# A change to a kernel

A Trainium2 kernel in raw Bass for eight cores. Each change is traced through the code before it is run; then its result is given, and at the end why.

## The inputs

From the reference program:

~~~python
kernel_name = 'mk_sandwich_d1_jaxref_1024_ee0b01'
def setup_inputs(seed: int = 0):
    np.random.seed(seed)
    _w = jnp.asarray
    def _L0_attn_setup():
        import jax, jax.numpy as jnp
        import numpy as np
        DIM = 1024
        def _circ_conv(x, key):
            D = x.shape[-1]
            return jnp.fft.irfft(jnp.fft.rfft(x, axis=-1) * jnp.fft.rfft(key), n=D, axis=-1)
        def _circ_corr(x, key):
            D = x.shape[-1]
            return jnp.fft.irfft(jnp.fft.rfft(x, axis=-1) * jnp.conj(jnp.fft.rfft(key)), n=D, axis=-1)
        key = jax.random.key(seed)
        k0, k1, k2 = jax.random.split(key, 3)
        B, T, D = (4, 2048, DIM)
        x = jax.random.normal(k0, (B, T, D), dtype=jnp.float32)
        bind_key = jax.random.normal(k1, (D,), dtype=jnp.float32) * 0.02
        unbind_key = jax.random.normal(k2, (D,), dtype=jnp.float32) * 0.02
        gate = jnp.ones((1,), dtype=jnp.float32)
        decay = jnp.asarray(0.9, dtype=jnp.float32)
        return {'x': x, 'bind_key': bind_key, 'unbind_key': unbind_key, 'gate': gate, 'decay': decay}
    _L0_attn_in = _L0_attn_setup()
    def _L0_ffn_setup():
        import jax, jax.numpy as jnp
        import numpy as np
        DIM = 1024
        HIDDEN = 3072
        SCALE = 1.0 / 127.0
        def _dequant(w_int, dtype):
            return w_int.astype(dtype) * jnp.asarray(SCALE, dtype)
        key = jax.random.key(seed)
        k_x, k_g, k_u, k_d = jax.random.split(key, 4)
        x = jax.random.normal(k_x, (4, 2048, DIM), dtype=jnp.float32)
        w_gate = jax.random.randint(k_g, (HIDDEN, DIM), -127, 128, dtype=jnp.int32)
        w_up = jax.random.randint(k_u, (HIDDEN, DIM), -127, 128, dtype=jnp.int32)
        w_down = jax.random.randint(k_d, (DIM, HIDDEN), -127, 128, dtype=jnp.int32)
        return {'x': x, 'w_gate': w_gate, 'w_up': w_up, 'w_down': w_down}
    _L0_ffn_in = _L0_ffn_setup()
    _d = {
        "L0_attn_x": _L0_attn_in["x"],
        "L0_attn_bind_key": _L0_attn_in["bind_key"],
        "L0_attn_unbind_key": _L0_attn_in["unbind_key"],
        "L0_attn_gate": _L0_attn_in["gate"],
        "L0_attn_decay": _L0_attn_in["decay"],
        "L0_ffn_w_gate": _L0_ffn_in["w_gate"],
        "L0_ffn_w_up": _L0_ffn_in["w_up"],
        "L0_ffn_w_down": _L0_ffn_in["w_down"],
    }
    _x0 = _d["L0_attn_x"]
    _d["L0_attn_x"] = jax.random.normal(jax.random.fold_in(jax.random.key(seed), 1), (8, 2048, 1024), dtype=_x0.dtype)
    del _x0
    return _d
~~~

## The kernel

This version passes the check below. Parts that the changes do not touch are left out, as marked.

~~~python
import itertools
import numpy as np
from contextlib import ExitStack
import concourse.bass as bass
import concourse.mybir as mybir
from concourse.bass_utils import run_bass_kernel_spmd
F32 = mybir.dt.float32
F16 = mybir.dt.float16
BF16 = mybir.dt.bfloat16
I32 = mybir.dt.int32
AF = mybir.ActivationFunctionType
ALU = mybir.AluOpType
TN = 16
ND = 8
NH = 24
NSLOT = 4
EPS = 1e-5
INV_D = 1.0 / 1024.0
INV127 = 1.0 / 127.0
UPS = INV127 * INV127
SLOTS = [(e, c) for c in range(2) for e in range(NSLOT)] + [(e, c) for e in range(NSLOT, 16) for c in range(2)]
UP_END = {e: max(n for n, (f, c) in enumerate(SLOTS) if f == e) for e in range(16)}
SCAN = {16 + 24 * (ch - 2) + d: (ch, d) for ch in (2, 3) for d in range(ND)}
RETR = {25 + 24 * (t // 4 - 2) + 4 * (t % 4) - (t == 15): t for t in range(8, 16)}
X1 = {s + 2: t for s, t in RETR.items()}
LN2 = {s + 3: t for s, t in RETR.items()}
STAT = {16 + 2 * i: 12 + i for i in range(4)}
XHAT = {24 + 4 * i: 12 + i for i in range(4)}
FOLD = {26 + 4 * i: 12 + i for i in range(4)}
TSUM = {41 + 2 * i: i for i in range(4)}
X2 = {s + 4: t for s, t in RETR.items() if t < 14}
TURN = {s + 7 + (t == 12): t for s, t in RETR.items() if t < 14}
X2T2 = {s + 8: t for s, t in RETR.items() if t < 13}
ORD_OUT = [tuple(t for j in range(4) for t in (8 * hf + 4 + j, 8 * hf + j)) for hf in range(2)]
class Sig:
    def __init__(self, sem, step, at, counting):
        self.sem, self.step, self.at, self.n, self.counting = sem, step, at, 0, counting
    def up(self, *item):
        self.n += self.step
        self.at[item] = self.n
        return self.sem, self.step
    def __getitem__(self, item):
        item = item if isinstance(item, tuple) else (item,)
        return self.sem, self.at.get(item, self.step) if self.counting else self.at[item]
def build_nc():
    at = {}
    program(at, True)
    return program(at, False)
def wslot(e):
    return e % 4 if e < 12 else e % 3
def wprev(e):
    return max((f for f in range(e) if wslot(f) == wslot(e)), default=None)
def program(at, counting):
    nc = bass.Bass("TRN2", target_bir_lowering=False)
    xin = nc.dram_tensor("xin", [TN, 128, 1024], F32, kind="ExternalInput")
    hki = nc.dram_tensor("hki", [128, 789], F32, kind="ExternalInput")
    csti = nc.dram_tensor("csti", [128, 256], F16, kind="ExternalInput")
    csei = nc.dram_tensor("csei", [128, 384], F16, kind="ExternalInput")
    cspi = nc.dram_tensor("cspi", [128, 512], F16, kind="ExternalInput")
    idni = nc.dram_tensor("idni", [128, 128], F16, kind="ExternalInput")
    scai = nc.dram_tensor("scai", [128, 2], F32, kind="ExternalInput")
    wgu = nc.dram_tensor("wgu", [NH, 128, 2048], I32, kind="ExternalInput")
    wdt = nc.dram_tensor("wdt", [128, NH * 1024], I32, kind="ExternalInput")
    xsp = nc.dram_tensor("xsp", [TN, 128, 1024], F32)
    out = nc.dram_tensor("out", [TN, 128, 1024], F32, kind="ExternalOutput")
    es = ExitStack()
    def sig(name, step=1):
        return Sig(es.enter_context(nc.semaphore("s_" + name)), step, at.setdefault(name, {}), counting)
    def dsig(name):
        return sig(name, 16)
    top = [16512]
    def sbuf(name, cols, dt, nbytes, off=None):
        if off is None:
            off = top[0]
            top[0] += (nbytes + 31) // 32 * 32
        return nc.alloc_sbuf_tensor_at(name, [128, cols], dt, offset=off), off
    X, XOFF = [], []
# ... lines 78 to 83 left out
    HOFF = [h0 + 2048 * e for e in range(NH)]
    WD, WDOFF = sbuf("wd", NH * 1024, F16, NH * 2048)
    WGU, WOFF = [], []
# ... lines 87 to 90 left out
    V, VOFF = [], []
# ... lines 92 to 96 left out
    SIL = [sbuf(f"sil{i}", 512, F16, 1024)[0] for i in range(2)]
    G, GOFF = sbuf("g", 1408, BF16, 2816)
    PW, _ = sbuf("pw", 512, F32, 2048)
    L, _ = sbuf("l", 512, F16, 1024)
    IDN, _ = sbuf("idn", 128, F16, 256)
    STA, _ = sbuf("sta", 12 * 8, F32, 48 * 8)
    MV, _ = sbuf("mv", 2 * TN, F32, 8 * TN)
# ... lines 104 to 106 left out
    Z, NHF, ONCE, HG = col("z", 1), col("nhf", 1), col("once", 1), col("hg", 1)
# ... lines 108 to 110 left out
    MA, TA, MB, TB, GF = col("ma"), col("ta"), col("mb"), col("tb"), col("gf")
    assert top[0] <= 229368, top[0]
    LF, _ = sbuf("lf", 512, F32, 2048, HOFF[0])
    CST, _ = sbuf("cst", 256, F16, 512, HOFF[1])
    CSE, _ = sbuf("cse", 384, F16, 768, HOFF[1] + 512)
    HKF, _ = sbuf("hkf", 789, F32, 3156, HOFF[2])
    WARM, _ = sbuf("warm", 512, BF16, 1024, HOFF[5])
    HK, _ = sbuf("hk", 789, BF16, 1578, HOFF[8])
    CSP, _ = sbuf("csp", 512, F16, 1024, HOFF[9])
    WGU.append(sbuf("wgu3", 2048, F16, 4096, HOFF[12])[0])
    XH = [[sbuf(f"xh{c}_{i}", 1024, F16, 2048, HOFF[b + i])[0] for i in range(4)] for c, b in enumerate((20, 12, 20, 20))]
    ZT = [sbuf(f"zt{c}", 4096, BF16, 8192, HOFF[b])[0] for c, b in enumerate((16, 8, 16, 16))]
    XT = [sbuf(f"xt{i}", 1024, F16, 2048, HOFF[14 + i])[0] for i in range(2)]
    G32, _ = sbuf("g32", 1024, F32, 4096, WDOFF + 5 * 8192)
    GP, _ = sbuf("gp", 896, BF16, 1792, WDOFF + 5 * 8192 + 4096)
    GM, _ = sbuf("gm", 896, BF16, 1792, WDOFF + 5 * 8192 + 4096 + 1792)
    G2, _ = sbuf("g2", 1024, F32, 4096, WDOFF + 4 * 8192)
    JNK = [sbuf(f"jnk{i}", 1024, BF16, 2048, HOFF[6 + i])[0] for i in range(2)]
# ... lines 129 to 132 left out
    WP = [[sbuf(f"wp{i}{j}", 2048, F16, 4096, o)[0] for j, o in enumerate(oo)]
          for i, oo in enumerate(((XOFF[0], XOFF[1]), (XOFF[2], XOFF[3]), (XOFF[7], HOFF[22])))]
    WPH, _ = sbuf("wph", 8192, F16, 16384, HOFF[16])
    WS = [[sbuf(f"ws{i}{j}", 1536, F16, 3072, XOFF[4] + 6144 * i + 3072 * j)[0] for j in range(2)] for i in range(2)]
    HALL1, _ = sbuf("hall1", 22 * 1024, F16, 22 * 2048, HOFF[0])
    HTOP, _ = sbuf("htop", 2 * 1024, F16, 2 * 2048, XOFF[2])
    WA = [[sbuf(f"wa{k}{j}", 2048, F16, 4096, o)[0] for j, o in enumerate(oo)]
          for k, oo in ((8, (WDOFF + 4 * 8192, WDOFF + 4 * 8192 + 4096)), (9, (HOFF[20], WOFF[1])),
                        (10, (XOFF[7], HOFF[22])), (11, (WOFF[2], WOFF[0])))]
    TA_ = [sbuf(f"ta{i}", 2048, F16, 4096, XOFF[i])[0] for i in range(4)]
    TS = (dict(zip((5, 6, 7, 4), ((TA_[0], 512, 0), (TA_[1], 512, 0), (TA_[2], 512, 0), (TA_[3], 512, 0)))),
# ... lines 144 to 146 left out
    SILP = SIL + [sbuf(f"silp{i}", 512, F16, 1024, VOFF[1] + 2048 + 1024 * i)[0] for i in range(2)]
# ... lines 148 to 151 left out
    SH = [[sbuf(f"sh{i}{j}", 1536, F16, 3072, o)[0] for j, o in enumerate(oo)]
          for i, oo in enumerate(((XOFF[7], XOFF[6] + 1024, WOFF[2]), (XOFF[0], XOFF[0] + 3072, XOFF[3]),
                                  (XOFF[4], XOFF[4] + 3072, XOFF[4] + 6144)))]
    XR = [None] * TN
    for t, o in zip(ORD_OUT[0][0:4] + ORD_OUT[1], XOFF[0:4] + XOFF[8:12] + WOFF + [XOFF[7]]):
        XR[t] = sbuf(f"xr{t}", 1024, F32, 4096, o)[0]
    HR = [sbuf(f"hr{i}", 4096, F32, 16384, HOFF[8 * i])[0] for i in range(3)]
    HRP = {6: (0, 0), 2: (1, 256), 7: (1, 0), 3: (2, 256)}
    ps = lambda n, cols, dt: es.enter_context(nc.psum_tensor(n, [128, cols], dt))
    PA, PB, PC = ps("pa", 1024, F32), ps("pb", 1024, F32), ps("pc", 1024, F32)
    PS = ps("psc", 512, F32)
    PT = ps("pt", 1024, F16)
    SR = [PA[:, 0:512], PA[:, 512:1024], PS[:], PC[:, 0:512], PC[:, 512:1024]]
    RP = [PB, PC]
# ... lines 166 to 175 left out
    gate_done, up_done, block_done, down_done, prod_done = (sig(n) for n in ("gate", "up", "block", "down", "prod"))
    v_const, bn_done, stat_done, zt_v, s8_done, v_half = (sig(n) for n in ("vconst", "bn", "stat", "ztv", "s8", "vhalf"))
    v_done, x1_done, x2t_v, folded, fold_strip = (sig(n) for n in ("v", "x1", "x2tv", "fold", "gfold"))
    h_done, token_sum, part_done, fin_done = (sig(n) for n in ("h", "tsum", "part", "fin"))
# ... lines 180 to 184 left out
    def zt0(d):
        return zt_v[0, d] if d in (0, 3, 4) else zt_a[0, d]
    def wcol(hf, k, j, col, n):
        if (hf, k) == (1, 2):
            o = 1024 * (4 * j + col // 512) + col % 512
            return WPH[:, o:o + n]
        return (WP[k % 3] if hf else WA[k - 8])[j][:, col:col + n]
    PAIRS = ((8, 9, 10, 11), tuple(range(12)))
    PAIR_BANKS, pair_free, DB, db_free = [{}, {}], {}, [], {}
    ring = ["pc", "pc1", "ps", "pa0", "pa1", "pb0", "pb1"]
    last = {"pc": v_done[15, 1], "pc1": v_done[15, 1], "ps": zt_v[3, 5], "pa0": silu_done[30], "pa1": h_done[30],
            "pb0": silu_done[31], "pb1": h_done[31]}
    for hf in range(2):
# ... lines 198 to 213 left out
    BK = {"pa0": PA[:, 0:512], "pa1": PA[:, 512:1024], "pb0": PB[:, 0:512], "pb1": PB[:, 512:1024],
          "pc": PC[:, 0:512], "pc1": PC[:, 512:1024], "ps": PS[:]}
    GU = ((PA, "pa0", "pa1"), (PB, "pb0", "pb1"))
# ... lines 217 to 219 left out
    def x2_buf(t):
        return X2S2[t % 2] if t >= 8 else X2S1 if t % 2 else X2S
    def hcol(hf, f, col, n):
        ten, f = (HTOP, f - 22) if hf and f >= 22 else ((HALL, HALL1)[hf], f)
        return ten[:, 1024 * f + col:1024 * f + col + n]
    def x2n(c, d, i=None):
        if i is None:
            return X2N[:].rearrange("p (i c d t) -> p i c d t", c=2, d=ND, t=128)[:, :, c, d, :]
        o = 2048 * i + 1024 * c + 128 * d
        return X2N[:, o:o + 512].rearrange("p (d t) -> p d t", d=4)
    def tw(p, q):
        if p in (1, 2, 3, 7):
            row, c = {1: (0, 0), 2: (1, 0), 3: (1, 512), 7: (0, 512)}[p]
            return WD[:].rearrange("p (k r c) -> p k r c", r=2, c=1024)[:, 4 * q:4 * q + 4, row, c:c + 512]
        ten, o = (TW1, 2048 * q) if p == 5 else (TW2[q], 0) if p == 6 else (TW4, 2048 * q)
        return ten[:, o:o + 2048].rearrange("p (k c) -> p k c", c=512)
    def xr(t, lo=0, hi=1024):
        if t in HRP:
            i, o = HRP[t]
            return HR[i][:].rearrange("p (b c) -> p b c", c=512)[:, :, o:o + 128]
        return XR[t][:, lo:hi]
    def dram3(t, ap):
        return ap[t, :, :].rearrange("p (b c) -> p b c", c=128) if t in HRP else ap[t, :, :]
    def tensor_program(e):
        free = {}
        def scan_group(ch, d, bank, wait):
            if wait:
                e.wait_ge(*wait)
            for sg in range(4):
                i = e.matmul(bank[:, 128 * sg:512], XH[ch][sg][:, 128 * d:128 * d + 128], L[:, 0:512 - 128 * sg],
                             start=(sg == 0), stop=(sg == 3), skip_group_check=True)
            i.then_inc(*scanned.up(ch, d))
        def key_products(fc):
            if fc == 0:
                e.wait_ge(*v_const["hk"])
            for a in range(ND):
                i = e.matmul(PC[:, 512 * fc:512 * fc + 512], HK[:, 135 * fc + a:135 * fc + a + 128],
                             HK[:, 270 + a:270 + a + 512], start=(a == 0), stop=(a == ND - 1))
            i.then_inc(*key_done.up(fc))
        def scan_first():
            e.wait_ge(*v_const["l"])
            e.wait_ge(*xh_a[0])
            e.wait_ge(*xh_p[0])
            for d in range(ND):
                i = e.matmul(PA[:, 128 * d:128 * d + 128], XH[0][0][:, 128 * d:128 * d + 128], L[:, 0:128],
                             start=True, stop=True)
            i.then_inc(*zf_done.up())
        def scan_next(d, wait, first=False):
            if wait:
                e.wait_ge(*wait)
            if first:
                e.wait_ge(*a_const["l2"])
            for sg in range(4):
                if first and sg:
                    for w in ((xh_p[1],), (xh_a[2],), (xh_a[3], xh_p[3]))[sg - 1]:
                        e.wait_ge(*w)
                lo, off = (0, 128) if sg == 0 else (128 * sg - 128, 0)
                i = e.matmul(SR[d % 5][:, lo:384], XH[0][sg][:, 128 * d:128 * d + 128], L[:, off:off + 384 - lo],
                             start=(sg == 0), stop=(sg == 3), skip_group_check=True)
            i.then_inc(*scanned.up(0, d))
        def retrieve(t, fc, wait=None):
            pair = RP[t % 2]
            ch, j = t // 4, t % 4
            if wait:
                e.wait_ge(*wait)
            for a in range(ND):
                if fc == 0 and t == 0 and a in (0, 4):
                    e.wait_ge(*(zt_v["first"] if a == 0 else zt_a["first"]))
                if fc == 0 and t == 1:
                    e.wait_ge(*zt0(a))
                if fc == 0 and t == 5 and a in (0, 3, 5):
                    e.wait_ge(*zt_v[1, a])
                off = (512 * fc - 128 * a) % 1024
                i = e.matmul(pair[:, 512 * fc:512 * fc + 512], ZT[ch][:, 512 * a + 128 * j:512 * a + 128 * j + 128],
                             G[:, off:off + 512], start=(a == 0), stop=(a == ND - 1))
            i.then_inc(*retrieved.up(t, fc))
        def retrieve_folded(t):
            ch, j = t // 4, t % 4
            e.wait_ge(*(v_done[t - 1, 1] if t % 4 else zt_v[ch, 7]))
            if t == 8:
                e.wait_ge(*fold_strip["gp"])
                e.wait_ge(*fold_strip["gm"])
            for a in range(ND):
                g, off, lo = (GP, 384 - 128 * a, 0) if a < 4 else (GM, 896 - 128 * a, 512)
                i = e.matmul(PC[:, lo:lo + 512], ZT[ch][:, 512 * a + 128 * j:512 * a + 128 * j + 128],
                             g[:, off:off + 512], start=(a % 4 == 0), stop=(a % 4 == 3))
            i.then_inc(*retrieved.up(t, 1))
        def turn(t, *waits):
            e.wait_ge(*x2_done[t])
            for w in waits:
                e.wait_ge(*w)
            for d in range(ND):
                i = e.transpose(PT[:, 128 * d:128 * d + 128], x2_buf(t)[:, 128 * d:128 * d + 128], IDN[:])
            i.then_inc(*turned.up(t))
        def gate_up(n, half):
            f, c = SLOTS[n]
            ten, k0, k1 = GU[n % 2]
            if half == 0 and (c == 0 or n >= 8):
                e.wait_ge(*w_in[wslot(f)][f])
            if n == 0 and half == 0:
                e.wait_ge(*x2t_a[0])
                e.wait_ge(*x2t_v[3])
            if n == 4 and half == 0:
                e.wait_ge(*x2t_v[6])
                e.wait_ge(*x2t_a[7])
            if n >= 2:
                e.wait_ge(*(h_done[n - 2] if half else silu_done[n - 2]))
            else:
                e.wait_ge(*((zt_v[1, 6] if half == 0 else zt_v[1, 7]) if n == 0 else v_done[6]))
            for d in range(ND):
                i = e.matmul(ten[:, 512 * half:512 * half + 512], WGU[wslot(f)][:, 1024 * half + 128 * d:1024 * half + 128 * d + 128],
                             X2T[:, 1024 * d + 512 * c:1024 * d + 512 * c + 512], start=(d == 0), stop=(d == ND - 1))
            i.then_inc(*(up_done if half else gate_done).up(n))
        e.wait_ge(*v_const["warm"])
        for _ in range(28):
            e.matmul(PB[:, 0:512], WARM[:, 0:128], WARM[:], start=True, stop=True)
        key_products(0)
        scan_first()
        key_products(1)
        e.wait_ge(*v_const["gr"])
        e.wait_ge(*a_const["g", 1])
        retrieve(0, 0)
        retrieve(0, 1)
        scan_next(0, zt_v["first"], first=True)
        scan_next(2, None)
        scan_next(1, zt_a["first"])
        scan_next(5, zt0(0))
        scan_next(7, zt0(2))
        scan_next(3, v_const["g32"])
        scan_next(4, None)
        scan_next(6, zt0(1))
        retrieve(1, 0, zt0(4))
        retrieve(1, 1)
        retrieve(2, 0, v_done[0])
        retrieve(2, 1)
        for w in (xh_a[4], xh_p[5], xh_a[6], xh_a[7]):
            e.wait_ge(*w)
        scan_group(1, 2, SR[2], zt0(7))
        scan_group(1, 0, SR[0], zt0(5))
        scan_group(1, 1, SR[1], zt0(6))
        retrieve(3, 0, v_done[1])
        retrieve(3, 1)
        scan_group(1, 5, SR[2], zt_v[1, 2])
        scan_group(1, 3, SR[0], zt_v[1, 0])
        scan_group(1, 4, SR[1], zt_v[1, 1])
        turn(0, idn_in[0])
        scan_group(1, 6, SR[0], zt_v[1, 3])
        scan_group(1, 7, SR[1], zt_v[1, 4])
        retrieve(5, 0, v_done[3])
        retrieve(5, 1)
# ... lines 370 to 389 left out
        SB = (PC[:, 0:512], PC[:, 512:1024], PS)
        for s in range(16, 64):
            gate_up(s // 2, s % 2)
            if s in SCAN:
                ch, d = SCAN[s]
                if d == 0:
# ... lines 396 to 398 left out
                    else:
                        for w in (v_done[11, 1], folded[15]):
                            e.wait_ge(*w)
                scan_group(ch, d, SB[d % 3], zt_v[ch, d - 3] if d >= 3 else zt_v[1, 5] if ch == 2 else zt_v[2, 5])
            if s in RETR:
                retrieve_folded(RETR[s])
            if s in TURN:
                turn(TURN[s], x2t_a[TURN[s] - 1])
        def block(hf, k, m, p, key, first, last):
            S = WS[k % 2][m]
            raw = {1: (0, 0), 2: (0, 512), 4: (1, 512), 7: (1, 0)}.get(p)
            col = {5: 0, 6: 512, 3: 1024}.get(p)
            def moving(d):
                if hf and p in (1, 2, 3, 5):
                    r, c = {1: (0, 0), 2: (1, 0), 3: (1, 1), 5: (0, 1)}[p]
                    return x2n(c, 4 * r + d)
                ten, step, at = {1: (X2T, 1024, 0), 2: (X2T, 1024, 4096), 3: (X2T, 1024, 4608)}.get(p) or TS[hf][p]
                return ten[:, step * d + at:step * d + at + 512]
            for d in range(4):
                w = S[:, col + 128 * d:col + 128 * d + 128] if raw is None else wcol(hf, k, raw[0], 1024 * m + raw[1] + 128 * d, 128)
                i = e.matmul(BK[key], w, moving(d), start=(first and d == 0), stop=(last and d == 3), skip_group_check=True)
            i.then_inc(*block_done.up(hf, k, m, p))
        def pair(hf, k):
# ... lines 422 to 435 left out
            block(hf, k, 0, 2, a0, False, True)
            if hf == 0 and k in (9, 10):
                turn(5 + k, x2t_a[4 + k])
            e.wait_ge(*weight_sum[hf, k, 1, 4])
# ... lines 440 to 462 left out
        def product(hf, j, p, key, first, last, lo=0, hi=512, ks=range(NH // 2)):
            for k in ks:
                if p in (5, 6, 3):
                    w = SH[hf * (1 + j % 2)][(5, 6, 3).index(p)][:, 128 * k:128 * k + 128]
                else:
                    row, c = {1: (0, 0), 2: (1, 0), 4: (1, 512), 7: (0, 512)}[p]
                    w = hcol(hf, 2 * k + row, c + 128 * j, 128)
                if j < 2 and p == 1 and k == NH // 2 - 1:
                    e.wait_ge(*part_done[hf, 11, "h", 0])
                if hf == 0 and j == 0 and p in (1, 2) and k % 2 == 0:
                    e.wait_ge(*wd_in[k // 2][0])
                i = e.matmul(BK[key][:, 0:256] if lo else BK[key][:, 0:hi], w, tw(p, k // 4)[:, k % 4, lo:hi],
                             start=(first and k == 0), stop=(last and k == NH // 2 - 1), skip_group_check=True)
            if ks[-1] == NH // 2 - 1:
                i.then_inc(*prod_done.up(hf, j, p, lo))
        def p1(hf, j, ks=range(12)):
            if j == 0:
                e.wait_ge(*part_done[hf, 10, "h", 2])
            e.wait_ge(*db_free[hf, j, "a"])
            product(hf, j, 1, DB[hf][j]["a"], True, False, ks=ks)
        def p2(hf, j, ks=range(12)):
            if j == 0:
                e.wait_ge(*part_done[hf, 11, "h", 3])
            e.wait_ge(*down_copy[hf, j, "p1"])
            product(hf, j, 2, DB[hf][j]["a"], False, True, ks=ks)
        def p5(hf, j):
            if (hf, j) == (0, 0):
                e.wait_ge(*down_sum[5, 2])
            e.wait_ge(*h_sum[hf, j, 1, 1])
            e.wait_ge(*db_free[hf, j, "c"])
            product(hf, j, 5, DB[hf][j]["c"], True, False)
        def p6(hf, j):
            if (hf, j) == (0, 0):
                e.wait_ge(*down_sum[6, 2])
            e.wait_ge(*h_sum[hf, j, 1, 2])
            e.wait_ge(*down_copy[hf, j, "p1"])
            product(hf, j, 6, DB[hf][j]["b"], False, False)
        def p7(hf, j):
            if (hf, j) == (0, 0):
                e.wait_ge(*down_sum[7, 2])
            e.wait_ge(*h_sum[hf, j, 1, 3])
            e.wait_ge(*down_copy[hf, j, "u2"])
            product(hf, j, 7, DB[hf][j]["b"], False, False)
        def p4(hf, j):
            if (hf, j) == (0, 0):
                e.wait_ge(*down_sum[4, 2])
            e.wait_ge(*down_copy[hf, j, "u3"])
            product(hf, j, 4, DB[hf][j]["b"], False, True)
        def p3(hf, j):
            e.wait_ge(*h_sum[hf, j, 1, 4])
            e.wait_ge(*c_done[hf, j, "c", 1 if (hf, j) == (1, 3) else 0])
            if (hf, j) == (1, 3):
                product(hf, j, 3, DB[hf][j]["c"], False, True, 0, 256)
                product(hf, j, 3, DB[hf][j]["d"], False, True, 256, 512)
            else:
                product(hf, j, 3, DB[hf][j]["c"], False, True)
        def down(hf):
            half = range(6), range(6, 12)
            p1(hf, 0); p1(hf, 1); p2(hf, 0); p5(hf, 0); p6(hf, 0); p2(hf, 1, half[0]); p7(hf, 0); p2(hf, 1, half[1]); p4(hf, 0); p3(hf, 0)
            p5(hf, 1); p6(hf, 1); p1(hf, 2); p7(hf, 1); p2(hf, 2); p4(hf, 1); p3(hf, 1)
            p5(hf, 2); p6(hf, 2); p1(hf, 3, half[0]); p7(hf, 2); p1(hf, 3, half[1]); p4(hf, 2); p3(hf, 2)
            p5(hf, 3); p6(hf, 3); p2(hf, 3, half[0]); p7(hf, 3); p2(hf, 3, half[1]); p4(hf, 3); p3(hf, 3)
        free.update(pc=v_done[15, 1], pc1=v_done[15, 1], ps=zt_v[3, 5],
                    pa0=silu_done[30], pa1=h_done[30], pb0=silu_done[31], pb1=h_done[31])
        for k in PAIRS[0]:
# ... lines 528 to 533 left out
    def vector_program(e):
        def stats(t):
            e.wait_ge(*x_in[t][0])
            s = STA[:, 12 * (t % 8):12 * (t % 8) + 12]
            e.bn_stats(s[:, 0:6], X[t][:, 0:512])
            e.bn_stats(s[:, 6:12], X[t][:, 512:1024]).then_inc(*bn_done.up(t))
            e.wait_ge(*bn_done[t])
            e.bn_aggr(MV[:, 2 * t:2 * t + 2], s).then_inc(*stat_done.up(t))
        def next_out(d):
            e.wait_ge(*scanned[0, d])
            e.tensor_copy(ZT[0][:, 512 * d + 128:512 * d + 512], SR[d % 5][:, 0:384]).then_inc(*zt_v.up(0, d))
        def v_add(t):
            e.wait_ge(*retrieved[t, 1])
            e.wait_ge(*rows["nb1", t])
            if t >= 2:
                e.wait_ge(*x1_done[t - 2])
            e.scalar_tensor_tensor(V[t % 2][:], X[t][:], R1[:, t:t + 1], RP[t % 2][:], ALU.mult, ALU.add,
                                   accum_out=SV[:, t:t + 1]).then_inc(*v_done.up(t))
        def x1_add(t):
            e.wait_ge(*rows["r2", t])
            e.scalar_tensor_tensor(X[t][:], V[t % 2][:], R2[:, t:t + 1], X[t][:], ALU.mult, ALU.add,
                                   accum_out=SX[:, t:t + 1]).then_inc(*x1_done.up(t))
        def scan_out(ch, d, bank):
            e.wait_ge(*scanned[ch, d])
            e.scalar_tensor_tensor(ZT[ch][:, 512 * d:512 * d + 512], PW[:], S8[:, d:d + 1], bank[:],
                                   ALU.mult, ALU.add).then_inc(*zt_v.up(ch, d))
        def last_token(ch):
            e.tensor_copy(S8[:].rearrange("p (d o) -> p d o", o=1),
                          ZT[ch][:].rearrange("p (d t) -> p d t", d=ND)[:, :, 511:512]).then_inc(*s8_done.up(ch))
        def x2t_out(t):
            e.wait_ge(*turned[t])
            e.tensor_copy(x2t3[:, :, 128 * t:128 * t + 128], pt3).then_inc(*x2t_v.up(t))
        def fold(t):
            e.wait_ge(*(xh_a if t == 9 else xh_p)[t])
            dst, src = XH[t // 4][t % 4], XT[t % 2]
            e.tensor_tensor(dst[:, 0:512], src[:, 0:512], src[:, 512:1024], ALU.add)
            e.tensor_tensor(dst[:, 512:1024], src[:, 0:512], src[:, 512:1024], ALU.subtract).then_inc(*folded.up(t))
        def h_out(n):
            f, c = SLOTS[n]
            e.wait_ge(*silu_done[n])
            e.wait_ge(*up_done[n])
            e.scalar_tensor_tensor(hcol(0, f, 512 * c, 512), SIL[n % 2][:], UPS, GU[n % 2][0][:, 512:1024],
                                   ALU.mult, ALU.mult).then_inc(*h_done.up(n))
        def strip_fold():
            e.wait_ge(*v_const["g32"])
            e.tensor_tensor(G2[:, 0:512], G32[:, 0:512], G32[:, 512:1024], ALU.add).then_inc(*fold_strip.up("sum"))
            e.tensor_tensor(G2[:, 512:1024], G32[:, 0:512], G32[:, 512:1024], ALU.subtract).then_inc(*fold_strip.up("diff"))
            e.wait_ge(*a_const["gp"])
            e.tensor_copy(GP[:, 0:384], GP[:, 512:896]).then_inc(*fold_strip.up("gp"))
            e.wait_ge(*a_const["gm"])
            e.tensor_scalar(GM[:, 0:384], GM[:, 512:896], -1.0, None, ALU.mult).then_inc(*fold_strip.up("gm"))
        def v_folded(t):
            v, r1 = V[t % 2], R1[:, t:t + 1]
            e.wait_ge(*x1_done[t - 2])
            e.wait_ge(*retrieved[t, 1])
            e.wait_ge(*rows["nb1", t])
            for i, lo in enumerate((0, 512)):
                e.scalar_tensor_tensor(v[:, lo:lo + 512], X[t][:, lo:lo + 512], r1, PC[:, 0:512],
                                       ALU.mult, ALU.add).then_inc(*v_half.up(t, i))
            for i, (lo, s, acc) in enumerate(((0, 1.0, SV), (512, -1.0, SW))):
                e.wait_ge(*v_half[t, i])
                e.scalar_tensor_tensor(v[:, lo:lo + 512], PC[:, 512:1024], s, v[:, lo:lo + 512], ALU.mult, ALU.add,
                                       accum_out=acc[:, t:t + 1]).then_inc(*v_done.up(t, i))
        def token_sums(hf, i, last=False):
            def blk(r, c):
                return x2n(c, 4 * r, i) if hf else x2t3[:, 4 * r:4 * r + 4, 512 * c + 128 * i:512 * c + 128 * i + 128]
            def tv(p):
                if hf == 1 and p == 5:
                    return blk(0, 1)
                return TS[hf][p][0][:].rearrange("p (d t) -> p d t", d=4)[:, :, 128 * i:128 * i + 128]
            if last:
                e.tensor_tensor(tv(4), blk(1, 0), tv(6), ALU.subtract).then_inc(*token_sum.up(hf, i, 4))
                return
            e.tensor_tensor(tv(7), blk(1, 1), blk(0, 1), ALU.subtract).then_inc(*token_sum.up(hf, i, 1))
            e.wait_ge(*token_sum[hf, i, 1])
            e.tensor_tensor(tv(5), blk(0, 1), blk(0, 0), ALU.subtract).then_inc(*token_sum.up(hf, i, 2))
            e.wait_ge(*token_sum[hf, i, 2])
            e.tensor_tensor(tv(6), blk(1, 1), tv(5), ALU.subtract).then_inc(*token_sum.up(hf, i, 3))
            e.wait_ge(*token_sum[hf, i, 3])
            if hf == 0:
                e.tensor_tensor(tv(4), blk(1, 0), tv(6), ALU.subtract).then_inc(*token_sum.up(hf, i, 4))
        e.memset(WARM[:], 0.0).then_inc(*v_const.up("warm"))
        e.memset(Z[:], 0.0).then_inc(*v_const.up("z"))
        stats(0)
        e.wait_ge(*hk_in[0])
        e.tensor_copy(HK[:], HKF[:]).then_inc(*v_const.up("hk"))
        e.wait_ge(*a_const["lf"])
        e.tensor_tensor(L[:, 0:128], LF[:, 0:128], CST[:, 128:256], ALU.mult).then_inc(*v_const.up("l"))
        stats(1)
        e.wait_ge(*zf_done[()])
        e.tensor_copy(zt3[:, 0:4, 0:128], PA[:].rearrange("p (d t) -> p d t", d=ND)[:, 0:4, :]).then_inc(*zt_v.up("first"))
        e.wait_ge(*a_const["g", 0])
        e.tensor_copy(G[:, 1024:1408], G[:, 0:384]).then_inc(*v_const.up("gr"))
        stats(2)
        stats(3)
        e.wait_ge(*a_const["g", 1])
        e.tensor_copy(G32[:], PC[:]).then_inc(*v_const.up("g32"))
        stats(4)
        stats(5)
        next_out(0)
        stats(7)
        next_out(3)
        next_out(4)
        stats(6)
        e.wait_ge(*zt_a[0, 7])
        e.wait_ge(*zt_v[0, 4])
        last_token(0)
        v_add(0)
        stats(8)
        v_add(1)
        x1_add(0)
        v_add(2)
        x1_add(1)
        e.wait_ge(*a_const["pw"])
        e.wait_ge(*s8_done[0])
        scan_out(1, 1, SR[1]); scan_out(1, 2, SR[2]); scan_out(1, 0, SR[0])
        v_add(3)
        scan_out(1, 4, SR[1]); scan_out(1, 3, SR[0])
        x1_add(2)
        scan_out(1, 6, SR[0]); scan_out(1, 7, SR[1]); scan_out(1, 5, SR[2])
        e.wait_ge(*zt_v[1, 5])
        last_token(1)
        e.wait_ge(*s8_done[1])
        e.tensor_tensor(S8B[:, 0:4], S8[:, 0:4], S8[:, 4:8], ALU.add).then_inc(*s8_done.up("sum"))
        e.tensor_tensor(S8B[:, 4:8], S8[:, 0:4], S8[:, 4:8], ALU.subtract).then_inc(*s8_done.up("diff"))
        e.wait_ge(*s8_done["diff"])
        e.tensor_copy(S8[:], S8B[:]).then_inc(*s8_done.up("folded"))
        x1_add(3)
        x2t_out(1)
        v_add(5)
        stats(10)
        v_add(4)
        x1_add(5)
        x2t_out(2)
        x1_add(4)
        x2t_out(3)
        v_add(6)
        v_add(7)
        stats(11)
        stats(9)
        x1_add(6)
        x1_add(7)
        x2t_out(4)
        h_out(0)
        x2t_out(5)
        x2t_out(6)
        h_out(1); h_out(2); h_out(3)
        strip_fold()
        h_out(4)
        fold(11)
        h_out(5)
        fold(8)
        h_out(6)
        fold(9)
        h_out(7)
        fold(10)
        SB = (PC[:, 0:512], PC[:, 512:1024], PS)
        for s in range(16, 64):
            if s % 2:
                h_out(s // 2)
            if s in SCAN:
                ch, d = SCAN[s]
                if d == 0:
                    e.wait_ge(*s8_done["folded" if ch == 2 else 2])
                scan_out(ch, d, SB[d % 3])
                if (ch, d) == (2, 7):
                    e.wait_ge(*zt_v[2, 7])
                    last_token(2)
            if s in X1:
                x1_add(X1[s])
            if s in RETR:
                v_folded(RETR[s])
            if s in STAT:
                stats(STAT[s])
            if s in FOLD:
                fold(FOLD[s])
            if s in TSUM:
                if s == 41:
                    for t in range(4):
                        e.wait_ge(*spilled[t][0])
                token_sums(0, TSUM[s])
        def part(hf, k, name, m, dst, bank, src):
            e.tensor_tensor(dst, BK[bank], src[:], ALU.add).then_inc(*part_done.up(hf, k, name, m))
        def h_part(hf, k, i, r, c, src):
            e.wait_ge(*silu_part[hf, k, i])
            e.scalar_tensor_tensor(hcol(hf, 2 * k + r, 512 * c, 512), SILP[i][:], UPS, src,
                                   ALU.mult, ALU.mult).then_inc(*part_done.up(hf, k, "h", i))
        def pair(hf, k):
            (a0, b0, c0), (a1, b1, c1) = PAIR_BANKS[hf][k]
            e.wait_ge(*block_done[hf, k, 1, 2])
            if hf == 1 and k == 0:
                e.wait_ge(*prod_done[0, 3, 4, 0])
                e.wait_ge(*stored[6][0])
            if hf == 1 and k == 4:
                e.wait_ge(*stored[2][0])
                e.wait_ge(*stored[7][0])
            if hf == 1 and k == 8:
                e.wait_ge(*stored[3][0])
            h_part(hf, k, 0, 0, 0, BK[a1])
# ... lines 733 to 746 left out
        def add_back(t, cols=((0, 1024),)):
            for i, (lo, hi) in enumerate(cols):
                e.wait_ge(*y_done[t, i if len(cols) > 1 else 1])
                if i == 0:
                    e.wait_ge(*rows["gf", t])
                    e.wait_ge(*x_back[t][0])
                v = V[t % 8 < 4][:, lo:hi]
                if t in HRP:
                    v = v.rearrange("p (b c) -> p b c", c=128)
                e.scalar_tensor_tensor(xr(t, lo, hi), v, GF[:, t:t + 1], xr(t, lo, hi),
                                       ALU.subtract, ALU.add).then_inc(*fin_done.up(t, i))
# ... lines 758 to 813 left out
        def row_stats(hf, j, t, i, n, src):
            s = STA[:, 12 * j + (48 if t % 8 >= 4 else 0):][:, 0:6 * n]
            e.bn_stats(s[:, 6 * i:6 * i + 6], src).then_inc(*bn_done.up("y", t, i))
            if i == n - 1:
                e.wait_ge(*bn_done["y", t, i])
                e.bn_aggr(MV[:, 2 * t:2 * t + 2], s).then_inc(*stat_done.up("y", t))
                if t == 11:
                    e.wait_ge(*stat_done["y", t])
                    e.tensor_scalar(R1[:, t:t + 1], MV[:, 2 * t + 1:2 * t + 2], EPS, None, ALU.add).then_inc(*stat_done.up("eps"))
        def tile_pair(hf, j):
# ... lines 824 to 862 left out
            if more:
                h_sums(hf, j + 1, 0, (4,))
                h_sums(hf, j + 1, 1, (4,))
            if hf == 0 and j < 2:
                for i in (2 * j, 2 * j + 1):
                    token_sums(1, i)
# ... lines 869 to 899 left out
    def scalar_program(e):
        def xhat(t, lo=0, hi=1024):
            e.wait_ge(*rows["nb1", t])
            dst = XH[t // 4][t % 4] if t < 8 else XT[t % 2]
            e.activation(dst[:, lo:hi], X[t][:, lo:hi], AF.Identity, bias=NB1[:, t:t + 1],
                         scale=R1[:, t:t + 1]).then_inc(*xh_a.up(t))
        def gate_strip(fc):
            e.wait_ge(*key_done[fc])
            e.activation(G[:, 512 * fc:512 * fc + 512], PC[:, 512 * fc:512 * fc + 512], AF.Identity, bias=0.0,
                         scale=SCA[:, 1:2]).then_inc(*a_const.up("g", fc))
        def next_out(d):
            e.wait_ge(*scanned[0, d])
            e.activation(ZT[0][:, 512 * d + 128:512 * d + 512], SR[d % 5][:, 0:384], AF.Identity, bias=0.0,
                         scale=1.0).then_inc(*zt_a.up(0, d))
        def square(t):
            e.wait_ge(*(v_done[t] if t < 8 else v_done[t, 1]))
            j = next(turns) if t < 8 else 2
            if junk_last[j]:
                e.wait_ge(*junk_last[j])
            e.activation(JNK[j][:], V[t % 2][:], AF.Square, bias=NB1[:, t:t + 1], scale=1.0,
                         accum_out=SQV[:, t:t + 1]).then_inc(*sq_done.up(t))
            junk_last[j] = sq_done[t]
        def square_x(t):
            e.wait_ge(*x1_done[t])
            j = next(turns) if t < 8 else 2
            if junk_last[j]:
                e.wait_ge(*junk_last[j])
            e.activation(JNK[j][:], X[t][:], AF.Square, bias=MV[:, 2 * t:2 * t + 1], scale=-1.0,
                         accum_out=SQX[:, t:t + 1]).then_inc(*sqx_done.up(t))
            junk_last[j] = sqx_done[t]
        turns = itertools.cycle((0, 1))
        junk_last = [None, None, None]
        def x2_scale(t, *waits):
            e.wait_ge(*rows["nb3", t])
            for w in waits:
                e.wait_ge(*w)
            e.activation(x2_buf(t)[:], X[t][:], AF.Identity, bias=NB3[:, t:t + 1],
                         scale=R3[:, t:t + 1]).then_inc(*x2_done.up(t))
        def x2t_out(t):
            e.wait_ge(*turned[t])
            if t < 8:
                dst = x2t3[:, :, 128 * t:128 * t + 128]
            else:
                o = 2048 * (t % 4) + 1024 * (t // 4 - 2)
                dst = X2N[:, o:o + 1024].rearrange("p (d t) -> p d t", d=ND)
                e.wait_ge(*spilled[8 + t % 4][0])
            e.activation(dst, pt3, AF.Identity, bias=0.0, scale=1.0).then_inc(*x2t_a.up(t))
        def silu(n):
            e.wait_ge(*gate_done[n])
            if n >= 2:
                e.wait_ge(*h_done[n - 2])
            e.activation(SIL[n % 2][:], GU[n % 2][0][:, 0:512], AF.Silu, bias=Z[:],
                         scale=INV127).then_inc(*silu_done.up(n))
# ... lines 953 to 974 left out
        e.activation(PW[:], CSP[:], AF.Exp, bias=0.0, scale=LND[:]).then_inc(*a_const.up("pw"))
        next_out(2)
        next_out(1)
        xhat(4)
        next_out(5)
        next_out(6)
        next_out(7)
        xhat(7)
        square(0)
# ... lines 984 to 1026 left out
        for s in range(16, 64):
            if s % 2 == 0:
                silu(s // 2)
            if s in LN2 and s < 63:
                square_x(LN2[s])
            if s in X2:
# ... lines 1033 to 1041 left out
        def pair(hf, k):
            (a0, b0, c0), (a1, b1, c1) = PAIR_BANKS[hf][k]
            first = k == PAIRS[hf][0]
            def copy(name, m, dst, bank):
                e.activation(dst, BK[bank], AF.Identity, bias=0.0, scale=1.0).then_inc(*pair_copy.up(hf, k, name, m))
            def seed(m, a, b):
                e.wait_ge(*block_done[hf, k, m, 1])
                e.wait_ge(*pair_free[hf, k, b])
                copy("p1", m, BK[b], a)
            def silu_of(i, src):
                if not first:
                    e.wait_ge(*part_done[hf, k - 1, "h", i])
                elif hf == 0 and i < 2:
                    e.wait_ge(*h_done[30 + i])
                elif hf == 1:
                    e.wait_ge(*(part_done[0, 11, "h", i] if i < 2 else fin_done[3, 0]))
                e.activation(SILP[i][:], src, AF.Silu, bias=Z[:], scale=INV127).then_inc(*silu_part.up(hf, k, i))
            if first and hf:
                scale_row(0, 3, 7)
            seed(0, a0, b0)
            if first and hf:
                scale_row(0, 3, 3)
            elif first:
                square_x(15)
            seed(1, a1, b1)
            for m, b in ((0, b0), (1, b1)):
# ... lines 1068 to 1072 left out
                else:
                    e.wait_ge(*(c_done[0, 3, "c", 0] if hf else zt_v[3, 5]))
                copy("u2", m, U2[m][:], b)
            e.wait_ge(*block_done[hf, k, 0, 2])
            silu_of(0, BK[a0])
            for m, b in ((0, b0), (1, b1)):
# ... lines 1079 to 1085 left out
                copy("u3", m, U3[m][:], b)
            if hf == 0 and k < 11:
                x2t_out(5 + k)
            e.wait_ge(*part_done[hf, k, "c22", 0])
            silu_of(1, U3[0][:])
            e.wait_ge(*block_done[hf, k, 0, 4])
            silu_of(3, BK[b0])
            if hf == 0 and k < 10:
                x2_scale(6 + k, turned[4 + k])
            e.wait_ge(*part_done[hf, k, "c12", 0])
            silu_of(2, U2[0][:])
        def copy(name, hf, j, dst, src):
            e.activation(dst, src, AF.Identity, bias=0.0, scale=1.0).then_inc(*down_copy.up(hf, j, name))
        def seed_down(hf, j):
            e.wait_ge(*prod_done[hf, j, 1, 0])
            e.wait_ge(*db_free[hf, j, "b"])
            copy("p1", hf, j, BK[DB[hf][j]["b"]], BK[DB[hf][j]["a"]])
        def keep_u2(hf, j):
            e.wait_ge(*prod_done[hf, j, 6, 0])
            e.wait_ge(*(c_done[hf, j - 1, "c", 0] if j else silu_part[hf, 11, 2]))
            copy("u2", hf, j, U2[0][:], BK[DB[hf][j]["b"]])
        def keep_u3(hf, j):
            e.wait_ge(*prod_done[hf, j, 7, 0])
            e.wait_ge(*(y_done[8 * hf + 3 + j, 1] if j else silu_part[hf, 11, 1]))
            copy("u3", hf, j, U3[0][:], BK[DB[hf][j]["b"]])
        def scale_row(hf, j, t):
            a, b, c = (BK[DB[hf][j][n]] for n in "abc")
            e.wait_ge(*rows["r1y", t])
            e.wait_ge(*(fin_done[t - 1, 0] if j else part_done[hf, 11, "h", 2]))
            pieces = [(0, 512, b), (512, 1024, U3[0][:])] if t % 8 >= 4 else [(0, 512, a), (512, 1024, c)]
            if t == 11:
                pieces[1:] = [(512, 768, c[:, 0:256]), (768, 1024, BK[DB[hf][j]["d"]][:, 0:256])]
            for i, (lo, hi, src) in enumerate(pieces):
                e.activation(V[t % 8 < 4][:, lo:hi], src, AF.Identity, bias=0.0, scale=R1[:, t:t + 1]).then_inc(*y_done.up(t, i))
        def down(hf):
            ta, tb = 8 * hf, 8 * hf + 4
            seed_down(hf, 0); seed_down(hf, 1)
            keep_u2(hf, 0); keep_u3(hf, 0); scale_row(hf, 0, tb)
            keep_u2(hf, 1); scale_row(hf, 0, ta); seed_down(hf, 2); keep_u3(hf, 1); scale_row(hf, 1, tb + 1)
            keep_u2(hf, 2); scale_row(hf, 1, ta + 1); keep_u3(hf, 2); seed_down(hf, 3); scale_row(hf, 2, tb + 2)
            keep_u2(hf, 3); scale_row(hf, 2, ta + 2); keep_u3(hf, 3)
            if hf:
                scale_row(hf, 3, tb + 3); scale_row(hf, 3, ta + 3)
# ... lines 1129 to 1136 left out
    def gpsimd_program(e):
        def row(name, t, dst, src, s1, s2, op0, op1):
            e.tensor_scalar(dst[:, t:t + 1], src, s1, s2, op0, op1).then_inc(*rows.up(name, t))
        def power(name, t, dst):
            e.wait_ge(*rows[name + "a", t])
            e.tensor_tensor(dst[:, t:t + 1], dst[:, t:t + 1], NHF[:], ALU.pow).then_inc(*rows.up(name, t))
        def ln1_rows(t):
            e.wait_ge(*stat_done[t])
            row("r1a", t, R1, MV[:, 2 * t + 1:2 * t + 2], EPS, 1.0, ALU.add, ALU.mult)
            power("r1", t, R1)
            e.wait_ge(*rows["r1", t])
            row("nb1", t, NB1, MV[:, 2 * t:2 * t + 1], R1[:, t:t + 1], -1.0, ALU.mult, ALU.mult)
        def xhat(t, lo=0, hi=1024):
            e.wait_ge(*rows["nb1", t])
            dst = XH[t // 4][t % 4] if t < 8 else XT[t % 2]
            e.tensor_scalar(dst[:, lo:hi], X[t][:, lo:hi], R1[:, t:t + 1], NB1[:, t:t + 1], ALU.mult,
                            ALU.add).then_inc(*xh_p.up(t))
        def v_sum(t):
            e.wait_ge(*v_done[t, 1])
            e.tensor_tensor(SV[:, t:t + 1], SV[:, t:t + 1], SW[:, t:t + 1], ALU.add).then_inc(*rows.up("sv", t))
            e.wait_ge(*rows["sv", t])
        def lna_first(t):
            if t < 8:
                e.wait_ge(*v_done[t])
            row("ma", t, MA, SV[:, t:t + 1], INV_D, NB1[:, t:t + 1], ALU.mult, ALU.add)
            e.wait_ge(*rows["ma", t])
            row("ta", t, TA, MA[:, t:t + 1], MA[:, t:t + 1], EPS, ALU.mult, ALU.subtract)
        def lna_last(t):
            e.wait_ge(*sq_done[t])
            e.wait_ge(*rows["ta", t])
            row("r2a", t, R2, SQV[:, t:t + 1], INV_D, TA[:, t:t + 1], ALU.mult, ALU.subtract)
            power("r2", t, R2)
        def ln2_first(t):
            e.wait_ge(*x1_done[t])
            row("mb", t, MB, SX[:, t:t + 1], INV_D, MV[:, 2 * t:2 * t + 1], ALU.mult, ALU.subtract)
            e.wait_ge(*rows["mb", t])
            row("tb", t, TB, MB[:, t:t + 1], MB[:, t:t + 1], EPS, ALU.mult, ALU.subtract)
        def ln2_last(t):
            e.wait_ge(*sqx_done[t])
            e.wait_ge(*rows["tb", t])
            row("r3a", t, R3, SQX[:, t:t + 1], INV_D, TB[:, t:t + 1], ALU.mult, ALU.subtract)
            power("r3", t, R3)
            e.wait_ge(*rows["r3", t])
            row("nb3", t, NB3, SX[:, t:t + 1], -INV_D, R3[:, t:t + 1], ALU.mult, ALU.mult)
        def c2_row(t):
            row("nc2", t, NC2, SV[:, t:t + 1], INV_D, R2[:, t:t + 1], ALU.mult, ALU.mult)
        def load_w(f, *waits):
            if wprev(f) is not None:
                e.wait_ge(*up_done[UP_END[wprev(f)]])
            for w in waits:
                e.wait_ge(*w)
            e.dma_start(out=WGU[wslot(f)][:], in_=wgu[f, :, :]).then_inc(*w_in[wslot(f)].up(f))
        def load_wd(i):
            e.dma_start(out=WD[:, 4096 * i:4096 * i + 4096], in_=wdt[:, 4096 * i:4096 * i + 4096]).then_inc(*wd_in[i].up(0))
        def load_pair(hf, k, j, *waits):
            for w in waits:
                e.wait_ge(*w)
            if hf and k >= 3 and j == 0:
                e.wait_ge(*block_done[1, k - 3, 1, 3])
            if (hf, k) == (1, 2):
                dst = WPH[:].rearrange("p (b c) -> p b c", c=1024)[:, 4 * j:4 * j + 4, 0:512]
                src = wgu[2 * k + j, :, :].rearrange("p (b c) -> p b c", c=512)
            else:
                dst, src = (WP[k % 3] if hf else WA[k - 8])[j][:], wgu[2 * k + j, :, :]
            e.dma_start(out=dst, in_=src).then_inc(*wp_in[hf, k % 3, j].up(hf, k))
        def weight_sums(hf, k, m, *waits):
            S = WS[k % 2][m]
# ... lines 1204 to 1272 left out
        for s in range(16, 64):
            f, c = SLOTS[s // 2]
            if s % 2 and c:
                for g in range(8, 16):
                    if wprev(g) == f:
# ... lines 1278 to 1319 left out
        def down(t):
            e.wait_ge(*stat_done["y", t])
            if t == 11:
                e.wait_ge(*stat_done["eps"])
                e.tensor_tensor(R1[:, t:t + 1], R1[:, t:t + 1], NHF[:], ALU.pow).then_inc(*rows.up("r1y", t))
            else:
                row("r1ya", t, R1, MV[:, 2 * t + 1:2 * t + 2], EPS, 1.0, ALU.add, ALU.mult)
                power("r1y", t, R1)
            e.wait_ge(*rows["r1y", t])
            row("gf", t, GF, MV[:, 2 * t:2 * t + 1], R1[:, t:t + 1], NC2[:, t:t + 1], ALU.mult, ALU.add)
# ... lines 1330 to 1370 left out
        def back(t):
            e.wait_ge(*spilled[t][0])
            e.dma_start(out=xr(t), in_=dram3(t, xsp)).then_inc(*x_back[t].up(0))
        def store(t):
            for j, (lo, hi) in enumerate(((0, 512), (512, 768)) if t == 11 else ((0, 1024),)):
                e.wait_ge(*fin_done[t, j])
                dst = out[t, :, lo:hi] if t == 11 else dram3(t, out)
                e.dma_start(out=dst, in_=xr(t, lo, hi)).then_inc(*stored[t].up(j))
# ... lines 1379 to 1398 left out
        def _(e):
            sync_program(e)
        @block.gpsimd
        def _(e):
            gpsimd_program(e)
        @block.vector
        def _(e):
            vector_program(e)
        @block.scalar
        def _(e):
            scalar_program(e)
        @block.tensor
        def _(e):
            tensor_program(e)
# ... lines 1413 to 1450 left out
~~~

## The check

Each version is built for the chip and then run in the instruction-level simulator with its race detector on. The run must end, and the outputs must be finite and agree with the reference within bounds. A version can fail by a data race, a semaphore race, a deadlock, NaN or inf, wrong values, a read of memory that it has not written, or a refusal by the build. The simulator fills memory that was never written with NaN and refuses most reads of bytes that still belong to an earlier tile. The race detector takes semaphore waits and drains, with what follows from them, as order. Queue order serves between TensorE's matmuls and transposes, except in the row-tile case below; on another engine it does not order a compute instruction's write after an earlier compute instruction's read, whatever the distance. It also counts as data races, when nothing orders them, two engines on one PSUM bank and 32-partition quadrant, reads included; two matmuls from different row tiles of one tiling mode into one bank and quadrant; and two Pool instructions in which different Q7 cores both read or both write the same 16 partitions, the cores being counted from each operand's start partition. A wait on an engine's compute instruction covers its earlier compute instructions. Most reads of SBUF or PSUM bytes last written under another tensor's name are refused, padding included.

## Change 1, to the kernel above

~~~diff
--- before.py
+++ after.py
@@ -287,7 +287,7 @@
                     e.wait_ge(*(zt_v["first"] if a == 0 else zt_a["first"]))
                 if fc == 0 and t == 1:
                     e.wait_ge(*zt0(a))
-                if fc == 0 and t == 5 and a in (0, 3, 5):
+                if fc == 0 and t == 5 and a in (0, 3, 5, 6, 7):
                     e.wait_ge(*zt_v[1, a])
                 off = (512 * fc - 128 * a) % 1024
                 i = e.matmul(pair[:, 512 * fc:512 * fc + 512], ZT[ch][:, 512 * a + 128 * j:512 * a + 128 * j + 128],
@@ -629,8 +629,8 @@
         e.wait_ge(*a_const["g", 1])
         e.tensor_copy(G32[:], PC[:]).then_inc(*v_const.up("g32"))
         stats(4)
+        next_out(0)
         stats(5)
-        next_out(0)
         stats(7)
         next_out(3)
         next_out(4)
@@ -643,15 +643,15 @@
         v_add(1)
         x1_add(0)
         v_add(2)
-        x1_add(1)
         e.wait_ge(*a_const["pw"])
         e.wait_ge(*s8_done[0])
         scan_out(1, 1, SR[1]); scan_out(1, 2, SR[2]); scan_out(1, 0, SR[0])
+        x1_add(1)
         v_add(3)
-        scan_out(1, 4, SR[1]); scan_out(1, 3, SR[0])
+        scan_out(1, 4, SR[1]); scan_out(1, 3, SR[0]); scan_out(1, 5, SR[2])
         x1_add(2)
-        scan_out(1, 6, SR[0]); scan_out(1, 7, SR[1]); scan_out(1, 5, SR[2])
-        e.wait_ge(*zt_v[1, 5])
+        scan_out(1, 6, SR[0]); scan_out(1, 7, SR[1])
+        e.wait_ge(*zt_v[1, 7])
         last_token(1)
         e.wait_ge(*s8_done[1])
         e.tensor_tensor(S8B[:, 0:4], S8[:, 0:4], S8[:, 4:8], ALU.add).then_inc(*s8_done.up("sum"))
~~~

### Trace

1. Hunks in the diff's order.
- Tensor `retrieve`: for `fc == 0 and t == 5`, the waits on `zt_v[1, a]` grow from a in (0, 3, 5) to (0, 3, 5, 6, 7). Touches ZT[1] and PC.
- Vector: `next_out(0)` moves ahead of `stats(5)`. Touches PA bank 0 (SR[0]), ZT[0], STA slot 5, `zt_v`, `bn_done`, `stat_done`.
- Vector: `x1_add(1)` moves behind `scan_out` of (1,1), (1,2), (1,0). Touches X[1], V[1], `x1_done`.
- Vector: `scan_out(1, 5, SR[2])` moves from last to just before `x1_add(2)`. Touches PS, ZT[1], `zt_v`.
- Vector: the wait before `last_token(1)` becomes `zt_v[1, 7]`. Touches S8.

2. Semaphore numbering. `Sig.up` gives each item the running count in issue order, and the counting pass records it afresh. The `zt_v` order is now first=1, (0,0)=2, (0,3)=3, (0,4)=4, (1,1)=5, (1,2)=6, (1,0)=7, (1,4)=8, (1,3)=9, (1,5)=10, (1,6)=11, (1,7)=12. Previously (1,6)=10, (1,7)=11, (1,5)=12. Only the Vector engine increments it, so the count has one ordered source.

3. Does retrieve(5,0) read an unwritten strip of ZT[1]? At a=0 it waits for 7, covering strips 1, 2, 0, so a=1 and 2 are ready. At a=3 it waits for 9, covering 4 and 3. At a=5 it waits for 10, which no longer covers 6 and 7, but the added waits for 11 and 12 do. retrieve(5,1) follows on the same TensorE queue.

4. Does `last_token(1)` still see all of ZT[1], and is its write to S8 ordered after the reads of S8? The wait is for 12, the last `scan_out` of chunk 1. All eight strips are complete and all eight reads of S8 have finished. The old `zt_v[1, 5]` would now be too early, and the edit replaces it.

5. Early `next_out(0)`: can it block something its own input needs? It waits for `scanned[0, 0]`. That scan waits for `zt_v["first"]`, `a_const["l2"]`, and XH[0] tiles 0 to 3. Those tiles need stats 0 to 3, which are issued earlier. Before it, retrieve(0) needs `v_const["gr"]` and `a_const["g", 1]`; the gr copy is also earlier. `g32` likewise precedes. stats(5) feeds xhat(5), used first by the chunk 1 scans, which come after. The stats order stays 4, 5, 7, 6, so `stat_done` and `bn_done` keep their sequence.

6. `x1_add(1)` after three scan outputs: is there a cycle? scan_group(1,2), (1,0), (1,1) follow retrieve(2), which needs `v_done[0]`, and the XH[1] tiles. v_add(2) needs `x1_done[0]`, and x1_add(0) is ahead. No printed predecessor of these scans requires `x1_done[1]`. The scalar lines after `square(0)`, including xhat(6), are left out, so its place relative to square_x(1) is not visible.

7. The reuse of V[1]: v_add(3) overwrites it and waits for `x1_done[1]`; `x1_add(1)` is still immediately ahead of v_add(3). `x1_add(1)` waits for `rows["r2", 1]`, which follows v_add(1) and square(1). Its write of X[1] is therefore behind those reads.

8. `scan_out(1, 5)` early: TensorE issues chunk 1 as 2, 0, 1, retrieve(3), then 5, 3, 4, turn(0), 6, 7. The Vector order 4, 3, 5 asks for scans already issued by scan 4. Scan 5 waits for `zt_v[1, 2]`, an earlier output on the same PS bank. Scans 6 and 7 wait for (1,3) and (1,4), both ahead. turn(0) needs `x2_done[0]`, which rests on x1_add(0). `x1_add(2)` needs rows from v_add(2), which is earlier. No cycle appears.

9. Other consumers of the old last item. `scan_group` for ch == 2, d < 3 waits for `zt_v[1, 5]`, now 10. PS was read last in chunk 1 by exactly (1,5), so d=2 is covered. PC banks for d=0 and d=1 are not SR[0] to SR[2]; their d=0 waits are partly left out, but v_add(7) is the later PC reader there, not a chunk 1 scan output. gate_up(0) waits for `zt_v[1, 6]` on PA bank 0 and `zt_v[1, 7]` on PA bank 1, which are the right last readers: SR[0] ends with (1,6) and SR[1] with (1,7).

10. XH[1] storage is reused by `wgu3` at HOFF[12] and XT at HOFF[14] and HOFF[15]. The calls that fill them are left out; a wait there on `zt_v[1, 5]` would now be weaker. Nothing printed shows such a wait, so no finding is made.

11. Weighing: the printed dependencies all hold, with no new operand shape or buffer. The riskiest access is retrieve(5,0) reading strips 6 and 7, closed by `a in (0, 3, 5, 6, 7)`; next is S8, closed by `e.wait_ge(*zt_v[1, 7])`. The remaining risk, a race or a cycle, sits in unseen waits. The forecast is a pass.

Verdict before the run: it passes the check (chance of passing: 83 in 100).

### Result

The version passed the check.

## Why change 1 passed

A near version read memory that it had not written, or went out of bounds:

~~~text
RuntimeError: Attempt to read data for sbuf tensor zt1_126 (id: 89) accessed memory that's uninitialized
~~~

From that version to this one:

~~~diff
--- before.py
+++ after.py
@@ -288,5 +288,5 @@
                 if fc == 0 and t == 1:
                     e.wait_ge(*zt0(a))
-                if fc == 0 and t == 5 and a in (0, 3, 5):
+                if fc == 0 and t == 5 and a in (0, 3, 5, 6, 7):
                     e.wait_ge(*zt_v[1, a])
                 off = (512 * fc - 128 * a) % 1024
@@ -646,8 +646,8 @@
         e.wait_ge(*a_const["pw"])
         e.wait_ge(*s8_done[0])
-        scan_out(1, 2, SR[2]); scan_out(1, 0, SR[0]); scan_out(1, 1, SR[1])
+        scan_out(1, 1, SR[1]); scan_out(1, 2, SR[2]); scan_out(1, 0, SR[0])
         x1_add(1)
         v_add(3)
-        scan_out(1, 3, SR[0]); scan_out(1, 4, SR[1]); scan_out(1, 5, SR[2])
+        scan_out(1, 4, SR[1]); scan_out(1, 3, SR[0]); scan_out(1, 5, SR[2])
         x1_add(2)
         scan_out(1, 6, SR[0]); scan_out(1, 7, SR[1])
~~~

The place most easily broken is `retrieve(5, 0)`, whose matmuls read strips 0 to 7 of ZT[1]. In the passing kernel `zt_v[1, 5]` was the last chunk 1 output, value 12, so the wait at a = 5 also covered strips 6 and 7. Now (1,5) is 10, (1,6) is 11 and (1,7) is 12. The added items in `a in (0, 3, 5, 6, 7)` wait for 11 and 12 before those strips are read.

The near version waited only at 0, 3 and 5, with (1,5) already at 10. Its message names `zt1_126`, uninitialized, and not the strip; strip 6 is likely, being the first read with no wait. Earlier strips were covered there too: `v_done[3]` follows (1,2), (1,0), (1,1), and `scan_group(1, 6)` and `scan_group(1, 7)` had already waited for `zt_v[1, 3]` and `zt_v[1, 4]`. So the reordered scan lines are not what removes this fault; the two added waits are.

The rule comes from the code: `Sig.up` counts in issue order, so a wait covers only items issued up to it. The detector's acceptance of a wait on an engine's compute instruction as covering its earlier compute instructions is stated in the check. A chip run is not run.

The trace in hindsight. The forecast was right. Step 3 decided it: the waits 7, 9, 10, 11 and 12 recount correctly and cover all eight strips. Step 2's numbering, old and new, is also right. Step 7 is wrong in one word: before the change `x1_add(1)` was not immediately ahead of `v_add(3)`, since three `scan_out` calls stood between them, so its "still" is false; nothing rests on it, as `v_add(3)` waits for `x1_done[1]` either way. Steps 6 and 10 rest on left-out lines: the place of xhat(6) relative to square_x(1), and whatever fills XT and `wgu3`. Step 9 leaves partly hidden the first waits of chunk 2. The pass settles that none of these gave a deadlock or a detected race in this run; it says nothing further about the chip.

To carry over. When producers on one counting semaphore are reordered, recount each consumer that waited on the formerly last item and check that it still waits for every strip it reads.
